# A change to a kernel

A Trainium2 kernel in raw Bass. Each change is traced through the code before it is run; then its result is given, and at the end why.

## The inputs

The reference program's inputs, by name, type and shape:

~~~text
L0_attn_x: float32 [8, 1024, 256]
L0_attn_log_dt: float32 [256]
L0_attn_log_A_real: float32 [256, 32]
L0_attn_A_imag: float32 [256, 32]
L0_attn_C_real: float32 [256, 32]
L0_attn_C_imag: float32 [256, 32]
L0_attn_W: float32 [256, 256]
L0_attn_b: float32 [256]
L0_ffn_w1: float32 [8, 256, 1024]
L0_ffn_b1: float32 [8, 1024]
L0_ffn_w2: float32 [8, 1024, 256]
L0_ffn_b2: float32 [8, 256]
~~~

## The kernel

This version passes the check below. Parts that the changes do not touch are left out, as marked.

~~~python
from contextlib import ExitStack
import concourse.bass as bass
from concourse import mybir
F32 = mybir.dt.float32
F16 = mybir.dt.float16
I32 = mybir.dt.int32
ALU = mybir.AluOpType
ACT = mybir.ActivationFunctionType
P = 128
B, L, D = 8, 1024, 256
N = 32
E, F = 8, 1024
C = L // P
CB = C * B
SB = (C - 1) * B
J = P // N
Q = D // J
T = P + 1
GQ = 8
GC = GQ * J
G = Q // GQ
KD = D // P
KF = F // P
ST = 4
EPS = 1e-5
PI = 3.14159265358979
TWO_PI = 6.283185
INV_2PI = 0.15915494309189535
PI_HI, PI_LO = 6.28125, 0.0019353071795864769
LN2_HI, LN2_LO = 0.693359375, -2.12194440054690583e-4
EXP_STEPS = 15
MAGIC = 12582912.0
Y_SCALE, W_SCALE = 64.0, 64.0
C_ID, C_REV, C_POW, C_MASK = 0, P, 2 * P, 2 * P + T
C_END = C_MASK + GQ * GC
def mixer_prologue(nc, io, sh):
    with ExitStack() as ctx:
        def sb(name, shape, dt=F32):
            return ctx.enter_context(nc.sbuf_tensor(name, shape, dt))
        def sem(name):
            return ctx.enter_context(nc.semaphore(name))
# ... lines 42 to 53 left out
        ps = ctx.enter_context(nc.psum_tensor("psP", [P, 6, Q], F32))
# ... lines 55 to 63 left out
        def _(sp):
            sp.dma_start(logs[:, 0:P], io["log_A_real"].rearrange("(q j) n -> q (j n)", j=J)).then_inc(par_in, 16)
            for k, name in enumerate(("A_imag", "C_real", "C_imag")):
                sp.dma_start(par[:, k, :], io[name].rearrange("(q j) n -> q (j n)", j=J)).then_inc(par_in, 16)
            sp.dma_start(logs[:, P:P + J], io["log_dt"].rearrange("(q j) -> q j", j=J)).then_inc(par_in, 16)
            sp.dma_start(sh["const"][:], io["const"]).then_inc(const_in, 16)
            for b in range(B):
                sp.wait_ge(x_free, b + 1)
                sp.dma_start(xraw[:, b % 2], io["x"][b].rearrange("(c p) d -> p c d", p=P)).then_inc(x_in[b % 2], 16)
            sp.wait_ge(cst, 1)
            sp.dma_start(io["kpad"].rearrange("(h p) t -> p h t", p=P)[:, :, P:2 * P], zeros[:]).then_inc(pad_done, 16)
            sp.wait_ge(pad_done, 16)
        @block.scalar
        def _(act):
            act.sem_inc(e_done, 2)
            act.wait_ge(par_step, EXP_STEPS + 1)
            act.activation(w[:, 1], res[:, 0], ACT.Exp).then_inc(act_par, 1)
            act.activation(w[:, 2], res[:, 0], ACT.Tanh, scale=0.5).then_inc(act_par, 1)
            act.wait_ge(par_step, EXP_STEPS + 10)
            act.activation(w[:, 3], w[:, 11], ACT.Sin).then_inc(act_par, 1)
            act.activation(w[:, 4], w[:, 11], ACT.Sin, scale=0.5).then_inc(act_par, 1)
            with act.Fori(0, G // 2) as i:
                for p in range(2):
                    act.wait_ge(earg_ready, 2 * i + p + 1)
                    act.activation(sh["mag"][:, bass.ds((2 * i + p) * GQ, GQ), :], earg[:, p], ACT.Exp).then_inc(e_done, 1)
        @block.tensor
        def _(pe):
            pe.wait_ge(const_in, 16)
            pe.wait_ge(par_step, EXP_STEPS + 43)
            for k in range(6):
                last = pe.transpose(ps[:, k, :], res[:, k, :], ident[0:Q, 0:Q])
            last.then_inc(turned, 1)
        @block.gpsimd
        def _(pool):
# ... lines 98 to 103 left out
            with pool.Fori(0, G // 2) as i:
                for p in range(2):
                    pool.wait_ge(e_done, 2 * i + p + 1)
                    alpha = sh["modes"][:, 0, bass.ds((2 * i + p) * GQ, GQ)].unsqueeze(2).broadcast_to([P, GQ, T])
                    pool.tensor_tensor(earg[:, p], tcol.unsqueeze(1).broadcast_to([P, GQ, T]), alpha,
                                       ALU.mult).then_inc(earg_ready, 1)
        @block.vector
        def _(dve):
            steps = [0]
            def step(ins):
                steps[0] += 1
                ins.then_inc(par_step, 1)
                dve.wait_ge(par_step, steps[0])
# ... lines 117 to 134 left out
            def jn(ap):
                return ap.rearrange("q (j n) -> q j n", j=J)
# ... lines 137 to 171 left out
            def cmul(outr, outi, ar, ai_, br, bi):
                dve_t = w[:, 23]
                step(tt(dve_t, ai_, bi, ALU.mult))
                step(tt(outr, ar, br, ALU.mult))
                step(tt(outr, outr, dve_t, ALU.subtract))
                step(tt(dve_t, ai_, br, ALU.mult))
                step(tt(outi, ar, bi, ALU.mult))
                step(tt(outi, outi, dve_t, ALU.add))
# ... lines 180 to 183 left out
            with dve.Fori(0, B // 2) as i:
# ... lines 185 to 202 left out
                for p in range(2):
                    b = 2 * i + p
                    dve.wait_ge(rstd_ready, b + 1)
                    for c in range(C):
                        last = ts(sh["xn"][:, :, bass.ds(c * B + b, 1)].rearrange("p d o -> p (d o)"), xraw[:, p, c, :], small[:, p, 5, c:c + 1],
                                  rstd[:, p, c:c + 1], ALU.subtract, ALU.mult)
                    last.then_inc(x_free, 1)
            assert steps[0] == EXP_STEPS + 43, steps[0]
def mixer_groups(nc, io, sh):
    with ExitStack() as ctx:
        def sb(name, shape, dt=F32):
            return ctx.enter_context(nc.sbuf_tensor(name, shape, dt))
        def psum(name, shape, dt=F32):
            return ctx.enter_context(nc.psum_tensor(name, shape, dt))
        def sem(name):
            return ctx.enter_context(nc.semaphore(name))
# ... lines 219 to 235 left out
        half_pi = sb("half_pi", [P, 1])
        psY = psum("psY", [P, J, GQ, CB])
        psZ = psum("psZ", [P, 2, GQ // 2, 2, CB])
        psT = psum("psT", [P, 4, P])
        psK = psum("psK", [P, 512])
        cst = sem("cst_b")
        frac_step, trig_step, table_step, carry_step = (
# ... lines 243 to 250 left out
        GL = J
# ... lines 252 to 255 left out
        def mode(k, g):
            return sh["modes"][:, k, bass.ds(g * GQ, GQ)]
        def over(ap, *shape):
            for _ in shape:
                ap = ap.unsqueeze(len(ap.shape))
            return ap.broadcast_to([P, GQ, *shape])
        def groups(eng, body):
            body(0, 0, False)
            with eng.Fori(0, G // 2 - 1) as i:
                body(2 * i + 1, 1, False)
                body(2 * i + 2, 0, False)
            body(G - 1, 1, True)
        block = ctx.enter_context(nc.Block())
        @block.sync
        def _(sp):
            for g in range(G):
                sp.wait_ge(k_copied, g + 2)
                sp.dma_start(io["kpad"][g * GC:(g + 1) * GC, 0:P], ksb[:]).then_inc(k_stored, 16)
                sp.wait_ge(k_stored, 16 * g + 16)
                sp.wait_ge(toep_used, g + 1)
                src = bass.AP(io["kpad"].tensor, g * (GC * 2 * P), [[1, P], [2 * P, GC], [1, P]])
                sp.dma_start(toep[:], src).then_inc(toep_in, 16)
        @block.gpsimd
        def _(pool):
            def feed(g, p):
                if not (isinstance(g, int) and g < 2):
                    pool.wait_ge(k_done, g - 1)
                for k in range(2):
                    pool.tensor_tensor(weights[:, p, k], mask, over(mode(2 + k, g), GC), ALU.mult).then_inc(w_ready, 1)
            pool.memset(half_pi[:], PI / 2).then_inc(cst, 1)
            feed(0, 0)
            feed(1, 1)
            with pool.Fori(0, G // 2 - 1) as i:
                for p in range(2):
                    feed(2 * i + p + 2, p)
        @block.scalar
        def _(act):
            def trig(g):
                act.wait_ge(frac_step, 3 * g + 3)
                if not isinstance(g, int) or g > 0:
                    act.wait_ge(table_step, 2 * g)
                act.activation(sine[:], frac[:], ACT.Sin, scale=TWO_PI).then_inc(trig_step, 1)
                act.activation(cosine[:], frac[:], ACT.Abs).then_inc(trig_step, 1)
                act.wait_ge(trig_step, 3 * g + 2)
                act.activation(cosine[:], cosine[:], ACT.Sin, scale=-TWO_PI, bias=half_pi[:]).then_inc(trig_step, 1)
            def evacuate(g):
                if not isinstance(g, int) or g > 0:
                    act.wait_ge(z_ready, 2 * g)
                for k in range(4):
                    act.wait_ge(turned, 4 * g + k + 1)
                    act.activation(tin[:, 2 * k:2 * k + 2].rearrange("p q k t -> p (q k) t"), psT[:],
                                   ACT.Copy).then_inc(tin_ready, 1)
                act.wait_ge(k_done, g + 1)
                if not isinstance(g, int) or g > 0:
                    act.wait_ge(k_stored, 16 * g)
                act.activation(ksb[:], psK[0:GC, 0:P], ACT.Copy).then_inc(k_copied, 1)
            def stage(g, p):
                if not isinstance(g, int) or g > 0:
                    act.wait_ge(y_ready, J * g)
                act.activation(xg[:, p], sh["xn"][:, bass.ds(g * GC, GC), :], ACT.Copy).then_inc(x_staged, 1)
            def gelu(g):
                for j in range(J):
                    act.wait_ge(y_ready, J * g + j + 1 + J)
                    act.wait_ge(lo_done, J * g + j + 1)
                    act.activation(gl[:, j], psY[:, j], ACT.Gelu).then_inc(gelu_done, 1)
                for j in range(J):
                    act.wait_ge(gelu_done, J * g + j + 1 + J)
                    dst = y16[:, bass.ds(g * GC, GC), 0, :].rearrange("p (q j) c -> p j q c", j=J)[:, j]
                    act.activation(dst, gl[:, j], ACT.Copy, scale=Y_SCALE).then_inc(hi_done, 1)
            def body(g, p, last):
                if not last:
                    trig(g + 1)
                    stage(g + 1, 1 - p)
                    evacuate(g + 1)
                gelu(g)
# ... lines 331 to 339 left out
        def _(pe):
            def feed(g, p):
# ... lines 342 to 349 left out
                for q in range(GQ):
                    for k in range(2):
                        last = pe.matmul(psK[0:GC, 0:P], weights[:, p, k, q], table[:, p, k, q, 0:P],
                                         start=(q == 0 and k == 0), stop=(q == GQ - 1 and k == 1))
                last.then_inc(k_done, 1)
                pe.wait_ge(x_staged, g + 1)
                pe.wait_ge(tin_ready, 4 * g + 5)
                for h in range(2):
                    if not isinstance(g, int) or g > 0:
                        pe.wait_ge(z_step, 8 * g - 3 + 3 * h)
                    for q in range(GQ // 2):
# ... lines 361 to 367 left out
            def body(g, p, last_group):
                if not last_group:
                    feed(g + 1, 1 - p)
                pe.wait_ge(toep_in, 16 * g + 16)
# ... lines 372 to 378 left out
                for q in range(GQ):
                    for k in range(2):
                        for j in range(J):
                            last = pe.matmul(psY[:, j, q, B:CB], table[N * j:N * j + N, p, k, q, 0:P],
                                             z[N * j:N * j + N, q, k], start=False, stop=(k == 1),
                                             skip_group_check=True)
                            if q == GQ - 1 and k == 1:
                                last.then_inc(y_ready, 1)
            pe.sem_inc(toep_used, 1)
# ... lines 388 to 391 left out
        def _(dve):
            tt, ts, stt = dve.tensor_tensor, dve.tensor_scalar, dve.scalar_tensor_tensor
            def phases(g):
                tt(turns[:], tcol.unsqueeze(1).broadcast_to([P, GQ, T]), over(mode(1, g), T),
                   ALU.mult).then_inc(frac_step, 1)
                dve.wait_ge(frac_step, 3 * g + 1)
                ts(rounded[:], turns[:], MAGIC, None, ALU.add).then_inc(frac_step, 1)
                dve.wait_ge(frac_step, 3 * g + 2)
                if not isinstance(g, int) or g > 0:
                    dve.wait_ge(trig_step, 3 * g - 1)
                stt(out=frac[:], in0=rounded[:], scalar=MAGIC, in1=turns[:], op0=ALU.subtract,
                    op1=ALU.subtract).then_inc(frac_step, 1)
            def tables(g, p):
                dve.wait_ge(trig_step, 3 * g + 3)
                if not isinstance(g, int) or g > 0:
                    dve.wait_ge(y_ready, J * g)
                mag = sh["mag"][:, bass.ds(g * GQ, GQ), :]
                tt(table[:, p, 0], cosine[:], mag, ALU.mult).then_inc(table_step, 1)
                tt(table[:, p, 1], sine[:], mag, ALU.mult).then_inc(table_step, 1)
                dve.wait_ge(table_step, 2 * g + 2)
                last_power = table[:, p, 1, :, P:P + 1]
                ts(carry[:, p, :, 0:1], last_power, 1.0, None, ALU.mult).then_inc(carry_step, 1)
                ts(carry[:, p, :, 1:2], last_power, -1.0, None, ALU.mult).then_inc(carry_step, 1)
            def states(g, p):
# ... lines 416 to 419 left out
                for h in range(2):
# ... lines 421 to 423 left out
                    tt(za[:, rows], zp, dd[:, rows].unsqueeze(3).broadcast_to([P, half, 2, SB]), ALU.mult)\
                        .then_inc(z_step, 1)
                    di = sh["modes"][:, 5, bass.ds(g * GQ + h * half, half)]
                    tt(zb[:, rows], psZ[:, h, :, ::-1, 0:SB],
                       di.unsqueeze(2).unsqueeze(3).broadcast_to([P, half, 2, SB]), ALU.mult)\
# ... lines 429 to 431 left out
                    tt(z[:, rows], za[:, rows], zb[:, rows], ALU.add).then_inc(z_step, 1)
                dve.wait_ge(z_step, 8 * g + 8)
                dve.wait_ge(carry_step, 2 * g + 2)
                zc = z[:].rearrange("p q k (c b) -> p q k c b", b=B)
                a4 = za[:].rearrange("p q k (c b) -> p q k c b", b=B)
                b4 = zb[:].rearrange("p q k (c b) -> p q k c b", b=B)
                re = table[:, p, 0, :, P:P + 1].unsqueeze(3).broadcast_to([P, GQ, 2, B])
                im = carry[:, p].unsqueeze(3).broadcast_to([P, GQ, 2, B])
                n = 24 * g
                for c in range(1, C - 1):
                    tt(a4[:, :, :, c], zc[:, :, :, c - 1], re, ALU.mult).then_inc(rec_step, 1)
                    tt(b4[:, :, :, c], zc[:, :, ::-1, c - 1], im, ALU.mult).then_inc(rec_step, 1)
                    dve.wait_ge(rec_step, n + 4 * c - 2)
                    tt(a4[:, :, :, c], a4[:, :, :, c], b4[:, :, :, c], ALU.add).then_inc(rec_step, 1)
                    dve.wait_ge(rec_step, n + 4 * c - 1)
                    tt(zc[:, :, :, c], zc[:, :, :, c], a4[:, :, :, c], ALU.add).then_inc(rec_step, 1)
                    dve.wait_ge(rec_step, n + 4 * c)
            def remainders(g):
                for j in range(J):
                    dve.wait_ge(hi_done, J * g + j + 1)
                    part = y16[:, bass.ds(g * GC, GC)].rearrange("p (q j) k c -> p j q k c", j=J)[:, j]
                    stt(out=part[:, :, 1], in0=gl[:, j], scalar=Y_SCALE, in1=part[:, :, 0],
                        op0=ALU.mult, op1=ALU.subtract).then_inc(lo_done, 1)
            def body(g, p, last):
                if not last:
                    phases(g + 1)
                if not isinstance(g, int) or g > 0:
                    remainders(g - 1)
                if not last:
                    tables(g + 1, 1 - p)
                states(g, p)
            dve.sem_inc(lo_done, GL)
            phases(0)
            tables(0, 0)
            groups(dve, body)
            remainders(G - 1)
def feed_forward(nc, io, sh):
    S = B * L // (ST * P)
    PAIRS = ST // 2
    LN_STEPS = 10
    TERMS = ((0, 0), (0, 1), (1, 0))
    with ExitStack() as ctx:
        def sb(name, shape, dt=F32):
            return ctx.enter_context(nc.sbuf_tensor(name, shape, dt))
        def psum(name, shape, dt=F32):
            return ctx.enter_context(nc.psum_tensor(name, shape, dt))
        def sem(name):
            return ctx.enter_context(nc.semaphore(name))
        wp_raw = sb("wp_raw", [P, KD, D])
        wp = sb("wp", [P, 2, KD, D], F16)
        w1_raw = sb("w1_raw", [P, KD, F])
        w2_raw = sb("w2_raw", [P, KF, D])
        w1 = sb("w1", [P, 2, 2, KD, F], F16)
        w2 = sb("w2", [P, 2, 2, KF, D], F16)
        bias = sb("bias", [P, D])
        b1_raw = sb("b1_raw", [E * KF, P])
        b1 = sb("b1", [P, E * KF])
        b1_now = sb("b1_now", [P, 2, KF])
        b2 = sb("b2", [P, E, D])
        id16 = sb("id16", [P, P], F16)
        rev16 = sb("rev16", [P, P], F16)
        xres = sb("xres", [P, 4, ST, D])
        yT = sb("yT", [P, 2, KD, 2, P], F16)
        z = sb("zproj", [P, ST, D])
        hin = sb("hin", [P, ST, D])
        hin16 = sb("hin16", [P, 2, ST, D], F16)
        hT = sb("hT", [P, 2, 2, KD, ST, P], F16)
        a32 = sb("a32", [P, 2, ST * P])
        a16 = sb("a16", [P, 2, KF, ST * P], F16)
        ff = sb("ff", [P, 2, ST, D])
        NA, NX, NB = range(3)
        stats = sb("stats_c", [P, 3, ST, 6])
        small = sb("small_c", [P, 3, 4, ST])
        var = sb("var", [P, 3, ST])
        rstd = sb("rstd_c", [P, 3, ST])
        nmr = sb("nmr", [P, 3, ST])
        minus_half = sb("minus_half_c", [P, ST])
        ps_yT = psum("ps_yT", [P, 2, KD, 2, P])
        ps_z = psum("ps_z", [P, 2, D])
        ps_hT = psum("ps_hT", [P, 2, KD, 2, P], F16)
        ps_a = psum("ps_a", [P, 2, ST * P])
        ps_f = psum("ps_f", [P, PAIRS, 2, D])
        start_in, w1_in, w2_in, x_in, stored = (
            sem("start_in"), sem("w1_in"), sem("w2_in"), [sem(f"x_in_c{k}") for k in range(4)],
            [sem("stored0"), sem("stored1")])
        cst, b1_ready, id_done, turned_w, wp_hi, wp_lo, w1_hi, w1_lo, w2_hi, w2_lo = (
            sem("cst_c"), sem("b1_ready"), sem("id_done"), sem("turned_w"), sem("wp_hi"), sem("wp_lo"), sem("w1_hi"), sem("w1_lo"), sem("w2_hi"),
            sem("w2_lo"))
        yT_ready, yT_done, z_ready, hT_ready, hT_done = (
            sem("yT_ready"), sem("yT_done"), sem("z_ready_c"), sem("hT_ready"), sem("hT_done"))
        a_ready, a_hi, a_lo, f_ready = sem("a_ready"), sem("a_hi"), sem("a_lo"), sem("f_ready")
        ln_step, ln_var, ln_rstd, ln_nmr, ln_done = (
            [sem(f"{n}{k}") for k in range(3)] for n in ("ln_step", "ln_var", "ln_rstd", "ln_nmr", "ln_done"))
        x1_done, hin_hi, hin_lo, out_ready = sem("x1_done"), sem("hin_hi"), sem("hin_lo"), sem("out_ready")
        y16 = sh["xn"][:].bitcast(F16).rearrange("p d (k c) -> p d k c", k=2)
        ident = sh["const"][:, C_ID:C_ID + P]
        def windows(body):
            def run(eng):
                body(0, 0)
                with eng.Fori(0, (S - 4) // 4) as i:
                    for k in range(4):
                        body(4 * i + k + 1, (k + 1) % 4)
                for s in range(S - 3, S):
                    body(s, s % 4)
            return run
        def known(s, least):
            return not isinstance(s, int) or s >= least
        def there(s):
            return not isinstance(s, int) or s < S
        def expert(s, k, ahead=0):
            if isinstance(s, int):
                return (s + ahead) // 2
            return (s - k) // 2 + (k + ahead) // 2
        block = ctx.enter_context(nc.Block())
        @block.sync
        def _(sp):
            def load_w1(e):
                sp.dma_start(w1_raw[:], io["w1"][bass.ds(e, 1)].rearrange("o (k p) f -> p (o k) f", p=P)).then_inc(w1_in, 16)
            def load_w2(e):
                sp.dma_start(w2_raw[:], io["w2"][bass.ds(e, 1)].rearrange("o (k p) d -> p (o k) d", p=P)).then_inc(w2_in, 16)
            def load_x(s, k):
                sp.dma_start(xres[:, k], io["x"].rearrange("b (u t p) d -> (b u) p t d", p=P, t=ST)[bass.ds(s, 1)]
                             .rearrange("o p t d -> p (o t) d")).then_inc(x_in[k], 16)
            def store(s, k):
                sp.wait_ge(out_ready, s + 1)
                sp.dma_start(io["out"].rearrange("b (u t p) d -> (b u) p t d", p=P, t=ST)[bass.ds(s, 1)]
                             .rearrange("o p t d -> p (o t) d"), ff[:, k % 2]).then_inc(stored[k % 2], 16)
            sp.dma_start(wp_raw[:], io["W"].rearrange("(k p) d -> p k d", p=P)).then_inc(start_in, 16)
            sp.dma_start(b1_raw[:], io["b1"].rearrange("e (k p) -> (e k) p", p=P)).then_inc(start_in, 16)
            sp.dma_start(bias[:], io["b"].partition_broadcast(P)).then_inc(start_in, 16)
            for e in range(E):
                sp.dma_start(b2[:, e], io["b2"][e].partition_broadcast(P)).then_inc(start_in, 16)
            load_x(0, 0)
            load_w1(0)
            load_w2(0)
            load_x(1, 1)
            load_x(2, 2)
            sp.wait_ge(w1_lo, 1)
            load_w1(1)
            def body(s, k):
                if known(s, 1):
                    store(s - 1, k - 1)
                if there(s + 3):
                    load_x(s + 3, (k + 3) % 4)
                e = expert(s, k)
                if k % 2 == 0 and (not isinstance(s, int) or e + 1 < E):
                    sp.wait_ge(w2_lo, e + 1)
                    load_w2(e + 1)
                if k % 2 == 1 and (not isinstance(s, int) or e + 2 < E):
                    sp.wait_ge(w1_lo, e + 2)
                    load_w1(e + 2)
            windows(body)(sp)
            store(S - 1, (S - 1) % 4)
            for p in range(2):
                sp.wait_ge(stored[p], 16 * (S // 2))
        @block.gpsimd
        def _(pool):
            pool.memset(minus_half[:], -0.5).then_inc(cst, 1)
            pool.wait_ge(cst, 1)
            def power(n, s):
                pool.wait_ge(ln_var[n], s + 1)
                pool.tensor_tensor(rstd[:, n], var[:, n], minus_half[:], ALU.pow).then_inc(ln_rstd[n], 1)
                pool.wait_ge(ln_rstd[n], s + 1)
                pool.tensor_tensor(nmr[:, n], small[:, n, 0], rstd[:, n], ALU.mult).then_inc(ln_nmr[n], 1)
            def residual(s, k):
                for t in range(ST):
                    last = pool.tensor_scalar(z[:, t], z[:, t], small[:, NA, 0, t:t + 1], rstd[:, NA, t:t + 1],
                                              ALU.add, ALU.mult)
                last.then_inc(ln_done[NA], 1)
                pool.wait_ge(ln_done[NA], s + 1)
                pool.wait_ge(x_in[k], 16 * (s // 4) + 16 if isinstance(s, int) else 4 * (s - k) + 16)
                pool.tensor_tensor(xres[:, k], xres[:, k], z[:], ALU.add).then_inc(x1_done, 1)
            def finish(s, k):
                pool.wait_ge(ln_done[NB], s + 1)
                pool.tensor_tensor(ff[:, k % 2], ff[:, k % 2], xres[:, k], ALU.add).then_inc(out_ready, 1)
            def body(s, k):
                if there(s + 1):
                    power(NA, s + 1)
                    residual(s + 1, (k + 1) % 4)
                if known(s, 1):
                    power(NB, s - 1)
                if there(s + 1):
                    power(NX, s + 1)
                if known(s, 1):
                    finish(s - 1, (k - 1) % 4)
            power(NA, 0)
            residual(0, 0)
            power(NX, 0)
            windows(body)(pool)
            power(NB, S - 1)
            finish(S - 1, (S - 1) % 4)
        @block.scalar
        def _(act):
            def evacuate_yT(s, t):
                act.wait_ge(yT_ready, ST * s + t + 1)
                if known(s, 1) or t >= 2:
                    act.wait_ge(z_ready, PAIRS * s + t // 2)
                act.activation(yT[:, t % 2], ps_yT[:, t % 2], ACT.Copy).then_inc(yT_done, 1)
            def normalise(n, s, out, data):
                act.wait_ge(ln_nmr[n], s + 1)
                for t in range(ST):
                    last = act.activation(out[:, t], data[:, t], ACT.Identity, scale=rstd[:, n, t:t + 1],
                                          bias=nmr[:, n, t:t + 1])
                last.then_inc(ln_done[n], 1)
            def hidden(s, k, f):
                act.wait_ge(a_ready, KF * s + f + 1)
                if k % 2 == 0 and f == 0:
                    act.wait_ge(b1_ready, expert(s, k) + 1)
                b = b1_now[:, k // 2, f:f + 1]
                act.activation(a16[:, 0, f], ps_a[:, f % 2], ACT.Gelu_apprx_tanh, scale=1.0 / W_SCALE, bias=b)
                if known(s, 1) or f >= 2:
                    act.wait_ge(a_lo, KF * s + f - 1)
                act.activation(a32[:, f % 2], ps_a[:, f % 2], ACT.Gelu_apprx_tanh, scale=1.0 / W_SCALE,
                               bias=b).then_inc(a_hi, 1)
            def split_w1(e, ep):
                act.wait_ge(w1_in, 16 * e + 16)
                act.activation(w1[:, ep, 0], w1_raw[:], ACT.Copy, scale=W_SCALE).then_inc(w1_hi, 1)
            def split_w2(e, ep):
                act.wait_ge(w2_in, 16 * e + 16)
                act.activation(w2[:, ep, 0], w2_raw[:], ACT.Copy, scale=W_SCALE).then_inc(w2_hi, 1)
            def body(s, k):
                for f in range(KF):
                    hidden(s, k, f)
                if there(s + 2):
                    evacuate_yT(s + 2, 0)
                    evacuate_yT(s + 2, 1)
                if known(s, 1):
                    normalise(NB, s - 1, ff[:, (k - 1) % 2], ff[:, (k - 1) % 2])
                if there(s + 1):
                    normalise(NX, s + 1, hin, xres[:, (k + 1) % 4])
                if there(s + 2):
                    evacuate_yT(s + 2, 2)
                    evacuate_yT(s + 2, 3)
                e = expert(s, k)
                if k % 2 == 0 and (not isinstance(s, int) or e + 1 < E):
                    split_w1(e + 1, (k // 2 + 1) % 2)
                if k % 2 == 1 and (not isinstance(s, int) or e + 1 < E):
                    split_w2(e + 1, (k // 2 + 1) % 2)
            act.wait_ge(turned_w, 1)
            act.activation(wp[:, 0], ps_a[:, 0].rearrange("p (k e) -> p k e", k=KD), ACT.Copy, scale=W_SCALE)\
                .then_inc(wp_hi, 1)
            for t in range(ST):
                evacuate_yT(0, t)
            split_w1(0, 0)
            split_w2(0, 0)
            normalise(NX, 0, hin, xres[:, 0])
            for t in range(ST):
                evacuate_yT(1, t)
            windows(body)(act)
            normalise(NB, S - 1, ff[:, (S - 1) % 2], ff[:, (S - 1) % 2])
        @block.tensor
        def _(pe):
            def turn_y(s, k, t):
                if known(s, 1) or t >= 2:
                    pe.wait_ge(yT_done, ST * s + t - 1)
                e = expert(s, k)
                c = (k % 2) * ST + t
                for h in range(KD):
                    for part in range(2):
                        tile = y16[:, h * P:(h + 1) * P, part, bass.ds(c * B + e, 1)].rearrange("p d o -> p (d o)")
                        last = pe.matmul(ps_yT[:, t % 2, h, part], tile, rev16[:], start=True, stop=True)
                last.then_inc(yT_ready, 1)
            def project(s, r):
                if known(s, 1) or r == 1:
                    pe.wait_ge(ln_step[NA], LN_STEPS * s + 1 if r == 1 else LN_STEPS * s - LN_STEPS + 3)
                for t in range(2):
                    pe.wait_ge(yT_done, ST * s + 2 * r + t + 1)
                    n = 0
                    for wk, yk in TERMS:
                        for h in range(KD):
                            last = pe.matmul(ps_z[:, t], yT[:, t, h, yk], wp[:, wk, h], start=(n == 0), stop=(n == 5))
                            n += 1
                last.then_inc(z_ready, 1)
            def turn_h(s, r):
                pe.wait_ge(hin_lo, s + 1)
                if known(s, 1) or r == 1:
                    pe.wait_ge(hT_done, PAIRS * s + r)
                for t in range(2):
                    for h in range(KD):
                        for part in range(2):
                            last = pe.transpose(ps_hT[:, t, h, part], hin16[:, part, 2 * r + t, h * P:(h + 1) * P], id16[:])
                last.then_inc(hT_ready, 1)
            def layer1(s, k, f):
                ep = k // 2
                if known(s, 1) or f >= 2:
                    pe.wait_ge(a_hi, KF * s + f - 1)
                n = 0
                for wk, xk in TERMS:
                    for h in range(KD):
                        last = pe.matmul(ps_a[:, f % 2], w1[:, ep, wk, h, f * P:(f + 1) * P],
                                         hT[:, k % 2, xk, h].rearrange("p t n -> p (t n)"), start=(n == 0), stop=(n == 5))
                        n += 1
                last.then_inc(a_ready, 1)
            def layer2(s, k, t):
                ep = k // 2
                if t % 2 == 0 and (known(s, 1)):
                    pe.wait_ge(ln_step[NB], LN_STEPS * s - LN_STEPS + t + 1)
                for f in range(KF):
                    if t == 0:
                        pe.wait_ge(a_lo, KF * s + f + 1)
                    for n, (wk, ak) in enumerate(TERMS):
                        last = pe.matmul(ps_f[:, t // 2, t % 2], a16[:, ak, f, t * P:(t + 1) * P], w2[:, ep, wk, f],
                                         start=(f == 0 and n == 0), stop=(f == KF - 1 and n == 2))
                if t % 2 == 1:
                    last.then_inc(f_ready, 1)
            def body(s, k):
                pe.wait_ge(hT_done, PAIRS * s + PAIRS)
                if k % 2 == 0:
                    pe.wait_ge(w1_lo, expert(s, k) + 1)
                for f in range(KF):
                    layer1(s, k, f)
                nxt, nk, far, fk = s + 1, (k + 1) % 4, s + 2, (k + 2) % 4
                if there(far):
                    turn_y(far, fk, 0)
                    turn_y(far, fk, 1)
                if k % 2 == 0:
                    pe.wait_ge(w2_lo, expert(s, k) + 1)
                layer2(s, k, 0)
                layer2(s, k, 1)
                if there(far):
                    project(far, 0)
                    turn_y(far, fk, 2)
                    turn_y(far, fk, 3)
                layer2(s, k, 2)
                if there(nxt):
                    turn_h(nxt, 0)
                layer2(s, k, 3)
                if there(nxt):
                    turn_h(nxt, 1)
                if there(far):
                    project(far, 1)
            pe.wait_ge(start_in, 16 * (3 + E))
            for h in range(KD):
                for k in range(KD):
                    last = pe.transpose(ps_a[:, 0, h * D + k * P:h * D + (k + 1) * P], wp_raw[:, k, h * P:(h + 1) * P], ident)
            last = pe.transpose(ps_a[:, 1, 0:E * KF], b1_raw[:], ident[0:E * KF, 0:E * KF])
            last.then_inc(turned_w, 1)
            pe.wait_ge(id_done, 2)
            turn_y(0, 0, 0)
            turn_y(0, 0, 1)
            pe.wait_ge(wp_lo, 2)
            project(0, 0)
            turn_y(0, 0, 2)
            turn_y(0, 0, 3)
            project(0, 1)
            turn_y(1, 1, 0)
            turn_y(1, 1, 1)
            turn_h(0, 0)
            project(1, 0)
            turn_y(1, 1, 2)
            turn_y(1, 1, 3)
            turn_h(0, 1)
            project(1, 1)
            windows(body)(pe)
        @block.vector
        def _(dve):
            tt, ts, stt = dve.tensor_tensor, dve.tensor_scalar, dve.scalar_tensor_tensor
            def biased(n, s, r, out, data, scale, b):
                stt(out=out[:, 2 * r:2 * r + 2], in0=data, scalar=scale, in1=b.unsqueeze(1).broadcast_to([P, 2, D]),
                    op0=ALU.mult, op1=ALU.add).then_inc(ln_step[n], 1)
                dve.wait_ge(ln_step[n], LN_STEPS * s + 2 * r + 1)
                for t in range(2 * r, 2 * r + 2):
                    last = dve.bn_stats(stats[:, n, t], out[:, t])
                last.then_inc(ln_step[n], 1)
            def variance(n, s):
                st = [stats[:, n, :, k] for k in range(6)]
                sm = [small[:, n, k] for k in range(4)]
                if known(s, 1):
                    dve.wait_ge(ln_nmr[n], s)
                dve.wait_ge(ln_step[n], LN_STEPS * s + 4)
                tt(sm[0], st[1], st[4], ALU.add).then_inc(ln_step[n], 1)
                tt(sm[1], st[1], st[4], ALU.subtract).then_inc(ln_step[n], 1)
                tt(sm[2], st[2], st[5], ALU.add).then_inc(ln_step[n], 1)
                dve.wait_ge(ln_step[n], LN_STEPS * s + 7)
                stt(out=sm[3], in0=sm[1], scalar=0.25, in1=sm[1], op0=ALU.mult, op1=ALU.mult).then_inc(ln_step[n], 1)
                ts(sm[2], sm[2], 1.0 / D, EPS, ALU.mult, ALU.add).then_inc(ln_step[n], 1)
                ts(sm[0], sm[0], -0.5, None, ALU.mult).then_inc(ln_step[n], 1)
                dve.wait_ge(ln_step[n], LN_STEPS * s + 10)
                tt(var[:, n], sm[2], sm[3], ALU.add).then_inc(ln_var[n], 1)
            def z_pair(s, r):
                dve.wait_ge(z_ready, PAIRS * s + r + 1)
                if r == 0 and known(s, 1):
                    dve.wait_ge(x1_done, s)
                biased(NA, s, r, z, ps_z[:], 1.0 / (Y_SCALE * W_SCALE), bias[:])
            def f_pair(s, k, r):
                dve.wait_ge(f_ready, PAIRS * s + r + 1)
                if r == 0 and known(s, 2):
                    dve.wait_ge(stored[k % 2], stored_count(s, k))
                e = expert(s, k)
                biased(NB, s, r, ff[:, k % 2], ps_f[:, r], 1.0 / W_SCALE, b2[:, bass.ds(e, 1)].rearrange("p o d -> p (o d)"))
            def stored_count(s, k):
                return 16 * (s // 2) if isinstance(s, int) else 8 * (s - k % 2)
            def x1_statistics(s, k):
                dve.wait_ge(x1_done, s + 1)
                for t in range(ST):
                    last = dve.bn_stats(stats[:, NX, t], xres[:, k, t])
                last.then_inc(ln_step[NX], 4)
                variance(NX, s)
            def split_h(s):
                dve.wait_ge(ln_done[NX], s + 1)
                if known(s, 1):
                    dve.wait_ge(hT_ready, PAIRS * s)
                ts(hin16[:, 0], hin[:], 1.0, None, ALU.mult).then_inc(hin_hi, 1)
                dve.wait_ge(hin_hi, s + 1)
                tt(hin16[:, 1], hin[:], hin16[:, 0], ALU.subtract).then_inc(hin_lo, 1)
            def evacuate_h(s, k, r):
                dve.wait_ge(hT_ready, PAIRS * s + r + 1)
                for h in range(KD):
                    last = dve.tensor_copy(
                        hT[:, k % 2, :, h, 2 * r:2 * r + 2], ps_hT[:, :, h].rearrange("p t k n -> p k t n"))
                last.then_inc(hT_done, 1)
            def lower(s, f):
                dve.wait_ge(a_hi, KF * s + f + 1)
                tt(a16[:, 1, f], a32[:, f % 2], a16[:, 0, f], ALU.subtract).then_inc(a_lo, 1)
            def split_w(e, ep, w, raw, hi, lo):
                dve.wait_ge(hi, e + 1)
                stt(out=w[:, ep, 1], in0=raw[:], scalar=W_SCALE, in1=w[:, ep, 0], op0=ALU.mult,
                    op1=ALU.subtract).then_inc(lo, 1)
            def next_b1(e, ep):
                ts(b1_now[:, ep], b1[:, bass.ds(e * KF, KF)], 1.0, None, ALU.mult).then_inc(b1_ready, 1)
            def body(s, k):
                nxt, nk, far, fk = s + 1, (k + 1) % 4, s + 2, (k + 2) % 4
                lower(s, 0)
                if there(nxt):
                    z_pair(nxt, 1)
                lower(s, 1)
                if there(nxt):
                    variance(NA, nxt)
                lower(s, 2)
                if known(s, 1):
                    f_pair(s - 1, (k - 1) % 4, 1)
                lower(s, 3)
                if known(s, 1):
                    variance(NB, s - 1)
                for f in range(4, KF):
                    lower(s, f)
                if there(nxt):
                    x1_statistics(nxt, nk)
                e = expert(s, k)
                if k % 2 == 0 and (not isinstance(s, int) or e + 1 < E):
                    split_w(e + 1, (k // 2 + 1) % 2, w1, w1_raw, w1_hi, w1_lo)
                if k % 2 == 1 and (not isinstance(s, int) or e + 1 < E):
                    split_w(e + 1, (k // 2 + 1) % 2, w2, w2_raw, w2_hi, w2_lo)
                    next_b1(e + 1, (k // 2 + 1) % 2)
                if there(nxt):
                    split_h(nxt)
                if there(far):
                    z_pair(far, 0)
                f_pair(s, k, 0)
                if there(nxt):
                    evacuate_h(nxt, nk, 0)
                    evacuate_h(nxt, nk, 1)
            ts(id16[:], ident, 1.0, None, ALU.mult).then_inc(id_done, 1)
            ts(rev16[:], sh["const"][:, C_REV:C_REV + P], 1.0, None, ALU.mult).then_inc(id_done, 1)
            dve.wait_ge(turned_w, 1)
            dve.tensor_copy(b1[:], ps_a[:, 1, 0:E * KF]).then_inc(wp_lo, 1)
            dve.wait_ge(wp_hi, 1)
            stt(out=wp[:, 1], in0=ps_a[:, 0].rearrange("p (k e) -> p k e", k=KD), scalar=W_SCALE, in1=wp[:, 0],
                op0=ALU.mult, op1=ALU.subtract).then_inc(wp_lo, 1)
            z_pair(0, 0)
            z_pair(0, 1)
            variance(NA, 0)
            dve.wait_ge(wp_lo, 2)
            next_b1(0, 0)
            split_w(0, 0, w1, w1_raw, w1_hi, w1_lo)
            split_w(0, 0, w2, w2_raw, w2_hi, w2_lo)
            x1_statistics(0, 0)
            split_h(0)
            evacuate_h(0, 0, 0)
            z_pair(1, 0)
            evacuate_h(0, 0, 1)
            windows(body)(dve)
            f_pair(S - 1, (S - 1) % 4, 1)
            variance(NB, S - 1)
def sandwich(nc, io):
    with ExitStack() as ctx:
        sh = {"const": ctx.enter_context(nc.sbuf_tensor("constants", [P, C_END], F32)),
              "xn": ctx.enter_context(nc.sbuf_tensor("xn", [P, D, CB], F32))}
        with ExitStack() as mixer:
            sh["mag"] = mixer.enter_context(nc.sbuf_tensor("magnitudes", [P, Q, T], F32))
            sh["modes"] = mixer.enter_context(nc.sbuf_tensor("modes", [P, 6, Q], F32))
            mixer_prologue(nc, io, sh)
            mixer_groups(nc, io, sh)
        feed_forward(nc, io, sh)
_INS = ["L0_attn_x", "L0_attn_log_dt", "L0_attn_log_A_real", "L0_attn_A_imag", "L0_attn_C_real", "L0_attn_C_imag",
        "L0_attn_W", "L0_attn_b", "L0_ffn_w1", "L0_ffn_b1", "L0_ffn_w2", "L0_ffn_b2"]
def kernel(**inputs):
    import numpy as _np
    import concourse.bacc as _bacc
    from concourse import mybir as _mybir
    from concourse.bass_utils import run_bass_kernel_spmd as _run
    nc = _bacc.Bacc("TRN2", target_bir_lowering=False, num_devices=1)
    arrays, io = {}, {}
    for name in _INS:
        a = _np.ascontiguousarray(inputs[name])
        arrays[f"in_{name}_dram"] = a
        io[name.split("_", 2)[2]] = nc.dram_tensor(
            f"in_{name}_dram", a.shape, _mybir.dt.from_np(a.dtype), kind="ExternalInput").ap()
    const = _np.zeros((P, C_END), _np.float32)
    const[:, C_ID:C_ID + P] = _np.eye(P)
    const[:, C_REV:C_REV + P] = _np.eye(P)[::-1]
    const[:, C_POW:C_POW + P] = _np.arange(P)[::-1]
    const[:, C_POW + P] = P
    mask = const[:, C_MASK:].reshape(P, GQ, GC)
    for q in range(GQ):
        for j in range(J):
            mask[j * N:(j + 1) * N, q, J * q + j] = 1.0
    arrays["in_const_dram"] = const
    io["const"] = nc.dram_tensor("in_const_dram", const.shape, _mybir.dt.float32, kind="ExternalInput").ap()
    io["kpad"] = nc.dram_tensor("kpad", [D, 2 * P], _mybir.dt.float32, kind="Internal").ap()
    io["out"] = nc.dram_tensor("out_0_dram", [B, L, D], _mybir.dt.float32, kind="ExternalOutput").ap()
    sandwich(nc, io)
    r = _run(nc, [arrays], core_ids=[0])
    return r.results[0]["out_0_dram"]
~~~

## The check

Each version is built for the chip and then run in the instruction-level simulator with its race detector on. The run must end, and the outputs must be finite and agree with the reference within bounds. A version can fail by a data race, a semaphore race, a deadlock, NaN or inf, wrong values, a read of memory that it has not written, or a refusal by the build. The simulator fills memory that was never written with NaN and refuses most reads of bytes that still belong to an earlier tile. The race detector takes semaphore waits and drains, with what follows from them, as order. Queue order serves between TensorE's matmuls and transposes, except in the row-tile case below; on another engine it does not order a compute instruction's write after an earlier compute instruction's read, whatever the distance. It also counts as data races, when nothing orders them, two engines on one PSUM bank and 32-partition quadrant, reads included; two matmuls from different row tiles of one tiling mode into one bank and quadrant; and two Pool instructions in which different Q7 cores both read or both write the same 16 partitions, the cores being counted from each operand's start partition. A wait on an engine's compute instruction covers its earlier compute instructions. Most reads of SBUF or PSUM bytes last written under another tensor's name are refused, padding included.

## Change 1, to the kernel above

~~~diff
--- before.py
+++ after.py
@@ -509,8 +509,10 @@
         ps_yT = psum("ps_yT", [P, 2, KD, 2, P])
         ps_z = psum("ps_z", [P, 2, D])
         ps_hT = psum("ps_hT", [P, 2, KD, 2, P], F16)
-        ps_a = psum("ps_a", [P, 2, ST * P])
-        ps_f = psum("ps_f", [P, PAIRS, 2, D])
+        A_BANKS = 3
+        ps_a = psum("ps_a", [P, A_BANKS, ST * P])
+        ps_f1 = psum("ps_f1", [P, 2, D])
+        ps_f = [ps_a[:, 2].rearrange("p (t d) -> p t d", t=2), ps_f1]
         start_in, w1_in, w2_in, x_in, stored = (
             sem("start_in"), sem("w1_in"), sem("w2_in"), [sem(f"x_in_c{k}") for k in range(4)],
             [sem("stored0"), sem("stored1")])
@@ -638,10 +640,10 @@
                 if k % 2 == 0 and f == 0:
                     act.wait_ge(b1_ready, expert(s, k) + 1)
                 b = b1_now[:, k // 2, f:f + 1]
-                act.activation(a16[:, 0, f], ps_a[:, f % 2], ACT.Gelu_apprx_tanh, scale=1.0 / W_SCALE, bias=b)
+                act.activation(a16[:, 0, f], ps_a[:, f % A_BANKS], ACT.Gelu_apprx_tanh, scale=1.0 / W_SCALE, bias=b)
                 if known(s, 1) or f >= 2:
                     act.wait_ge(a_lo, KF * s + f - 1)
-                act.activation(a32[:, f % 2], ps_a[:, f % 2], ACT.Gelu_apprx_tanh, scale=1.0 / W_SCALE,
+                act.activation(a32[:, f % 2], ps_a[:, f % A_BANKS], ACT.Gelu_apprx_tanh, scale=1.0 / W_SCALE,
                                bias=b).then_inc(a_hi, 1)
             def split_w1(e, ep):
                 act.wait_ge(w1_in, 16 * e + 16)
@@ -713,24 +715,28 @@
                 last.then_inc(hT_ready, 1)
             def layer1(s, k, f):
                 ep = k // 2
-                if known(s, 1) or f >= 2:
-                    pe.wait_ge(a_hi, KF * s + f - 1)
+                if f >= A_BANKS:
+                    pe.wait_ge(a_hi, KF * s + f - A_BANKS + 1)
+                elif known(s, 1):
+                    pe.wait_ge(a_hi, KF * s)
+                    if f == 2:
+                        pe.wait_ge(ln_step[NB], LN_STEPS * s - LN_STEPS + 1)
                 n = 0
                 for wk, xk in TERMS:
                     for h in range(KD):
-                        last = pe.matmul(ps_a[:, f % 2], w1[:, ep, wk, h, f * P:(f + 1) * P],
+                        last = pe.matmul(ps_a[:, f % A_BANKS], w1[:, ep, wk, h, f * P:(f + 1) * P],
                                          hT[:, k % 2, xk, h].rearrange("p t n -> p (t n)"), start=(n == 0), stop=(n == 5))
                         n += 1
                 last.then_inc(a_ready, 1)
             def layer2(s, k, t):
                 ep = k // 2
-                if t % 2 == 0 and (known(s, 1)):
-                    pe.wait_ge(ln_step[NB], LN_STEPS * s - LN_STEPS + t + 1)
+                if t == 2 and known(s, 1):
+                    pe.wait_ge(ln_step[NB], LN_STEPS * s - LN_STEPS + 3)
                 for f in range(KF):
                     if t == 0:
                         pe.wait_ge(a_lo, KF * s + f + 1)
                     for n, (wk, ak) in enumerate(TERMS):
-                        last = pe.matmul(ps_f[:, t // 2, t % 2], a16[:, ak, f, t * P:(t + 1) * P], w2[:, ep, wk, f],
+                        last = pe.matmul(ps_f[t // 2][:, t % 2], a16[:, ak, f, t * P:(t + 1) * P], w2[:, ep, wk, f],
                                          start=(f == 0 and n == 0), stop=(f == KF - 1 and n == 2))
                 if t % 2 == 1:
                     last.then_inc(f_ready, 1)
@@ -818,7 +824,7 @@
                 if r == 0 and known(s, 2):
                     dve.wait_ge(stored[k % 2], stored_count(s, k))
                 e = expert(s, k)
-                biased(NB, s, r, ff[:, k % 2], ps_f[:, r], 1.0 / W_SCALE, b2[:, bass.ds(e, 1)].rearrange("p o d -> p (o d)"))
+                biased(NB, s, r, ff[:, k % 2], ps_f[r][:], 1.0 / W_SCALE, b2[:, bass.ds(e, 1)].rearrange("p o d -> p (o d)"))
             def stored_count(s, k):
                 return 16 * (s // 2) if isinstance(s, int) else 8 * (s - k % 2)
             def x1_statistics(s, k):
@@ -867,12 +873,6 @@
                     lower(s, f)
                 if there(nxt):
                     x1_statistics(nxt, nk)
-                e = expert(s, k)
-                if k % 2 == 0 and (not isinstance(s, int) or e + 1 < E):
-                    split_w(e + 1, (k // 2 + 1) % 2, w1, w1_raw, w1_hi, w1_lo)
-                if k % 2 == 1 and (not isinstance(s, int) or e + 1 < E):
-                    split_w(e + 1, (k // 2 + 1) % 2, w2, w2_raw, w2_hi, w2_lo)
-                    next_b1(e + 1, (k // 2 + 1) % 2)
                 if there(nxt):
                     split_h(nxt)
                 if there(far):
@@ -881,6 +881,12 @@
                 if there(nxt):
                     evacuate_h(nxt, nk, 0)
                     evacuate_h(nxt, nk, 1)
+                e = expert(s, k)
+                if k % 2 == 0 and (not isinstance(s, int) or e + 1 < E):
+                    split_w(e + 1, (k // 2 + 1) % 2, w1, w1_raw, w1_hi, w1_lo)
+                if k % 2 == 1 and (not isinstance(s, int) or e + 1 < E):
+                    split_w(e + 1, (k // 2 + 1) % 2, w2, w2_raw, w2_hi, w2_lo)
+                    next_b1(e + 1, (k // 2 + 1) % 2)
             ts(id16[:], ident, 1.0, None, ALU.mult).then_inc(id_done, 1)
             ts(rev16[:], sh["const"][:, C_REV:C_REV + P], 1.0, None, ALU.mult).then_inc(id_done, 1)
             dve.wait_ge(turned_w, 1)
~~~

### Trace

1. The hunks, in order.
 - PSUM allocation: `ps_a` grows from two to three banks, `ps_f` (two banks) becomes a list. Entry 0 is a view of `ps_a[:, 2]`; entry 1 is the new one-bank `ps_f1`.
 - ACT `hidden`: both reads of `ps_a` go from `f % 2` to `f % A_BANKS`. The `a32` slot stays at `f % 2`.
 - PE `layer1`: new waits on `a_hi`, plus one on `ln_step[NB]` at f = 2; destination bank `f % 3`.
 - PE `layer2`: the t = 0 wait on `ln_step[NB]` is dropped, the t = 2 wait stays; destination `ps_f[t // 2][:, t % 2]`.
 - DVE `f_pair`: source becomes `ps_f[r][:]`.
 - DVE `body`: `split_w` and `next_b1` move from before `split_h` to the end of the body.

2. PSUM space and operands. `ps_yT` takes 2·2·2·128·4 = 4096 bytes, two banks. `ps_z` takes 2048, `ps_hT` 8·128·2 = 2048, `ps_a` 3·2048, `ps_f1` 2·256·4 = 2048. That is 2+1+1+3+1 = 8 banks, exactly the PSUM size. The view `ps_a[:, 2]` is 512 fp32, split as t = 2, d = 256; each matmul output is 256 columns inside one bank. Shapes match the old `ps_f[:, r]`, and DVE reads only one PSUM tensor in that `stt`. This closes.

3. Layer 1 against its own bank reuse. With KF = 8, f = 0..7 uses banks 0,1,2,0,1,2,0,1. For f = 3 the wait is `a_hi >= 8s + 1`, which is `hidden(s, 0)`, the last reader of bank 0. For f = 5 it is 8s+3, `hidden(s, 2)`, bank 2. For f = 7 it is 8s+5, `hidden(s, 4)`, bank 1. For f < 3 with s ≥ 1 it is `a_hi >= 8s`, all of the previous trip. At s = 0, banks 0 and 1 held the setup transposes, whose readers end before `pe.wait_ge(wp_lo, 2)`; bank 2 is fresh. The `a_hi` increment sits on the second activation, and a wait on it covers ACT's earlier first read. This closes.

4. Layer 1 at f = 2 against DVE's read of `ps_f[0]`. Does `ln_step[NB] >= 10s - 9` mean that read is over? Per trip the semaphore counts 2 for r = 0, 2 for r = 1 and 6 in `variance`, ten in all. Value 10(s-1)+1 is the `stt` of `f_pair(s-1, ·, 0)`, the only reader of bank 2 as `ps_f[0]`. For s = 1 that is value 1, for s = 15 value 141. DVE issues it in `body(s-1)` after `f_ready >= 2(s-1)+1`, which PE gives in its own `body(s-1)`. No cycle, and the read is ordered. At f = 5 bank 2 follows the f = 2 wait. This direction closes.

5. The reverse direction: layer 2 at t = 0 writes bank 2, whose last layer 1 user is f = 5. What makes PE wait until ACT has finished reading f = 5 there? The readers are the two activations of `hidden(s, k, 5)`, with source `ps_a[:, 5 % 3]` = `ps_a[:, 2]`. Their end is `a_hi = 8s + 6`.
 The first write is `pe.matmul(ps_f[t // 2][:, t % 2], ..., start=(f == 0 and n == 0), ...)` with t = 0, f = 0, preceded by `pe.wait_ge(a_lo, KF * s + f + 1)`, that is `a_lo >= 8s + 1`.

6. Trip s = 0, k = 0, with PE's waits in queue order. Layer 1: f = 3..7 wait `a_hi` 1, 2, 3, 4, 5. The highest, 5, covers `hidden(0, 4)` only.
 Then `turn_y(2, 2, 0)` waits `yT_done >= 4·2 - 1 = 7` and `turn_y(2, 2, 1)` waits 8. Those eight evacuations are ACT's `evacuate_yT(0, ·)` and `evacuate_yT(1, ·)`, issued before `windows(body)(act)`, so before any `hidden`. `w2_lo >= 1` comes from DVE's setup `split_w`, also earlier.
 Layer 2, t = 0, f = 0 waits `a_lo >= 1`. DVE's `lower(0, 0)` increments it after `a_hi >= 1`. So PE may write bank 2 knowing only that `hidden(0, 4)` is done.

7. Could something else order `hidden(0, 5)`? Within layer 2, t = 0, the f = 5 matmuls wait `a_lo >= 6`, which follows `a_hi >= 6`; that would cover it. But matmuls f = 0..4 of t = 0, three each, precede that wait, and each writes the lower 256 columns of bank 2. Nor is there an order the other way: `hidden(0, 5)` waits `a_ready >= 6` and, for its second activation, `a_lo >= 4`, neither of which follows layer 2. The pair is unordered both ways. The bytes overlap as well: ACT reads all 512 columns, PE overwrites the first 256 from f = 0 on.

8. The middle trip s = 5, k = 1: PE's last `a_hi` wait is 45, the last `yT_done` wait is 4·7 = 28, from `evacuate_yT(6, 3)` in ACT's `body(4)`, and layer 2 starts on `a_lo >= 41`. `hidden(5, 5)` gives `a_hi = 46`. The same gap. At s = 15 there is no `turn_y` at all, and layer 2 starts on `a_lo >= 121` with `a_hi >= 125` known, against the needed 126. The gap is on every trip. In the old layout layer 2 had its own two banks, so `a_lo` at 8s+1 was enough for operand readiness.
 The Trainium skill's PSUM page says that TensorE writing while ScalarE reads one bank and quadrant raises a collision and must be guarded by semaphore per bank; here there is no such guard.

9. Layer 2 at t = 2 writes `ps_f1` after `ln_step[NB] >= 10s - 7`, the `stt` of `f_pair(s-1, ·, 1)`; ordered. The dropped t = 0 wait is implied by the f = 2 wait of layer 1 in the same body. This closes.

10. The moved splits, as a deadlock question. PE `body(s)`, k even, needs `w1_lo` and `w2_lo` at e+1; DVE gave these at the ends of `body(s-2)` and `body(s-1)`. DVE's end of `body(s-1)` waits on `hT_ready` from PE's `body(s-1)` and on ACT's split at its `body(s-1)` end, and ACT needs no DVE split of the same body there. `b1_ready` for `hidden` at k even is given by DVE `body(s-1)`, k odd. SP's waits `w2_lo >= e+1` and `w1_lo >= e+2` are met by the preceding trip. No cycle. The writes go to the other parity `ep`, later than before, so their earlier readers are at least as well ordered.

11. Weighing. Allocation, shapes, layer 1 reuse, DVE reads and the moved blocks hold. One fault stands: bank 2 is written by layer 2, t = 0, while `hidden(s, k, 5)` may still be reading it, first at s = 0, with no semaphore between. It does not depend on a schedule for the race detector, since no chain of waits exists. Wrong values could follow, but the race is met first. The forecast is a data race on PSUM.

Verdict before the run: it fails with a data race (chance of passing: 3 in 100).

### Result

The version failed with a data race.

~~~text
PsumBankConflict: PSUM bank conflict (core 0): PE WRITE(ps_a) and the earlier Activation READ(ps_a) both use PSUM bank 6, partitions 0-31, and nothing orders them: the earlier instruction is Activation instruction #175 and engine PE is only synchronized with Activation instructions through #173.
Prior Instruction I-2892 : ACT Activation wait:S[a_lo]>=4 out=[dt.float32@a32_set+512:[[1024, 128], [1, 512]]] in=[dt.float32@ps_a_set+1024:[[1536, 128], [1, 512]], dt.float32@b1_now_set+5:[[16, 128], [1, 1]], 0.015625, 0] func=ActivationFunctionType.Gelu_apprx_tanh  update:S[a_hi]++1
Current Instruction I-3659 :  PE Matmult wait:S[a_lo]>=1 out=[dt.float32@ps_a_set+1024:[[1536, 128], [1, 256]]] in=[dt.float16@w2_set:[[8192, 128], [1, 256]], dt.float16@a16_set:[[8192, 128], [1, 128]]] start_tensor_calc=True stop_tensor_calc=False tile_size=(128, 128) tile_position=(0, 0) 
~~~

## Trying a fix

Steps 5 to 7 found this. Activation #175 (I-2892) is the second read of `hidden(0, 0, 5)`; #173 ends `hidden(0, 0, 4)`. I-3659 is layer 2's first write, after `a_lo >= 1`. Before `t == 0`, PE must wait for `a_hi` at `8s + 6`.

~~~diff
--- before.py
+++ after.py
@@ -731,4 +731,6 @@
             def layer2(s, k, t):
                 ep = k // 2
+                if t == 0:
+                    pe.wait_ge(a_hi, KF * s + 6)
                 if t == 2 and known(s, 1):
                     pe.wait_ge(ln_step[NB], LN_STEPS * s - LN_STEPS + 3)
~~~

The count 8s + 6 covers both reads of `hidden(s, k, 5)`, the last from bank 2 in a trip, before layer 2 writes it. `f_ready` then orders DVE's read too. The new wait could deadlock, but `hidden(s, k, 5)` needs only layer 1 at f = 5 and `lower(s, 3)`, neither behind layer 2 of that trip. The moved splits remain the chief place for a hidden fault, though their waits recount cleanly. A pass is likely. Chance of passing: 93 in 100.

The patched version passed the check.

The pass confirms that `a_hi` at 8s + 6 supplies the missing order and that no further fault shows in this check; the patched version was not run on a chip. The patch cures the fault and keeps the whole change. It gives up the overlap of layer 2's first matmuls at t = 0 with `hidden(s, k, 5)`, which sharing bank 2 rules out. The moved splits passed with the rest, not tested alone.

## Why change 1 failed

A bank passed from one stage to another needs the new writer to be ordered after the last reader; operand readiness gives that order only where it follows that reader, and `a_lo` at 8s + 1 does not. In the kernel before the change, `ps_f` had two banks of its own, so `a_lo` sufficed against ACT. The Trainium skill's PSUM page says that a TensorE write and a ScalarE read on one bank and quadrant at once raise `PSUM_COLLISION`, with wrong read data, so a chip run can end in that error when the two overlap (not run).

The trace in hindsight. The forecast was right, by the real cause. Steps 5 to 7 decided it, and they hold.

Recounted and confirmed: eight PSUM banks, 46 against 45 at s = 5, 126 against 125 at s = 15, `yT_done` 28 at s = 5.

The message settles that no wait on PE before layer 2's first write covers the f = 5 read in trip 0. The patched version's pass settles, for this check, the questions of steps 4, 9 and 10 about `ln_step[NB]` and the moved splits. No second fault was named, and no step rested on left-out lines.

To carry over. When a PSUM output is moved into a bank that another stage rotates through, find the last reader of that bank in the rotation and check that a wait before the new writer's first write covers that reader, by its own count or by one that follows it. The waits for operands or for the rotation's last reuse serve only where they do.
